# A change to a kernel

A Trainium2 kernel in raw Bass. Each change is traced through the code before it is run; then its result is given, and at the end why.

## The inputs

The reference program's inputs, by name, type and shape:

~~~text
L0_attn_hidden_states: float32 [8, 1024, 256]
L0_attn_norm_w: float32 [256]
L0_attn_norm_b: float32 [256]
L0_attn_in_proj_w: float32 [256, 1024]
L0_attn_conv_w: float32 [512, 4]
L0_attn_conv_b: float32 [512]
L0_attn_x_proj_w: float32 [512, 96]
L0_attn_dt_proj_w: float32 [64, 512]
L0_attn_dt_proj_b: float32 [512]
L0_attn_A_log: float32 [512, 16]
L0_attn_D_param: float32 [512]
L0_attn_out_proj_w: float32 [512, 256]
L0_ffn_w_gate: float32 [704, 256]
L0_ffn_w_up: float32 [704, 256]
L0_ffn_w_down: float32 [256, 704]
~~~

## The kernel

This version passes the check below. Parts that the changes do not touch are left out, as marked.

~~~python
from contextlib import ExitStack
import concourse.bass as bass
from concourse import mybir
ALU = mybir.AluOpType
ACT = mybir.ActivationFunctionType
AX_X = mybir.AxisListType.X
F32 = mybir.dt.float32
BF16 = mybir.dt.bfloat16
I32 = mybir.dt.int32
P = 128
EPS = 1e-5
QBLOCK = 16
MAGIC = 1.5 * 2.0**22
EXPONENT = 0x7F800000
BELOW_ONE = 1.0 - 2.0**-23
KNEE = 2.0**22 * 77.0 / 64.0
ROOT = (0.17 * 2.0**22) ** 0.5
def span(eng, step, first, last, body, base):
    lo = body
    rounds = (last - body - lo) // body
    for i in range(first, lo):
        step(i, base + i)
    with eng.Fori(0, rounds) as it:
        for j in range(body):
            step(lo + j, it * body + (base + lo + j))
    for i in range(lo + rounds * body, last):
        step(i, base + i)
def blocks(ap):
    return ap.rearrange("p (n b) -> p n b", b=QBLOCK)
def spread(ap):
    return ap.unsqueeze(2).to_broadcast([ap.shape[0], ap.shape[1], QBLOCK])
class Alloc:
    def __init__(self, nc, ctx, prefix):
        self.nc, self.ctx, self.prefix = nc, ctx, prefix
    def sb(self, name, shape, dt=F32):
        return self.ctx.enter_context(self.nc.sbuf_tensor(self.prefix + name, shape, dt))
    def ps(self, name, shape, dt=F32):
        return self.ctx.enter_context(self.nc.psum_tensor(self.prefix + "ps_" + name, shape, dt))
    def sem(self, name):
        return self.nc.alloc_semaphore(name=self.prefix + name)
CHUNKS = 4
SLOTS = 16
NCH = 8
NST = 16
TAPS = 4
RANK = 64
QT = 256
RING = 8
class MixerConstants:
    def __init__(self, a, D, DI, XP):
        KD = D // P
# ... lines 52 to 72 left out
def prepare(nc, ctx, block, pst, w_gate, w_up, w_down, ident, wgu, wd, wgu_out, wd_out, stored, const, norm_w,
            norm_b, in_proj_w, conv_w, conv_b, x_proj_w, dt_proj_w, dt_proj_b, A_log, D_param, out_proj_w):
    F, D = w_gate.shape
    RG = 88
    NG = F // RG
    ND = D // P
    KD = -(-F // P)
    LASTK = F - (KD - 1) * P
    DI = conv_w.shape[0]
    a = Alloc(nc, ctx, "prep_")
    raw = [a.sb("gate", [RG, NG * D]), a.sb("up", [RG, NG * D]), a.sb("down", [P, ND * F])]
    xn = [a.sb(f"scaled{w}", r.shape) for w, r in enumerate(raw)]
    e = [a.sb(f"binade{w}", r.shape) for w, r in enumerate(raw)]
# ... lines 86 to 112 left out
    for s in range(ND):
        for k in range(KD):
            c = min(P, F - k * P)
            turns.append((2, raw[2][:, s * F + k * P:s * F + k * P + c], P, c,
                          wd[0:c, k, s * P:(s + 1) * P]))
    @block.sync
    def _(sp):
# ... lines 120 to 140 left out
    def _(pool):
        nc.gpsimd.memset(ident[:, :], 0.0).then_inc(ident_zero, 1)
        pool.wait_ge(ident_zero, 1)
        nc.gpsimd.affine_select(out=ident[:, :], in_=ident[:, :], compare_op=ALU.not_equal, fill=1.0,
                                base=0, pattern=[[-1, P]], channel_multiplier=1).then_inc(ident_done, 1)
        G = nc.gpsimd
        def divide(w):
            pool.wait_ge(scales_done, w + 1)
            G.tensor_tensor(blocks(xn[w][:, :]), blocks(raw[w][:, :]), spread(recip[w][:, :]), ALU.mult)\
             .then_inc(divided, 1)
# ... lines 151 to 153 left out
        def then(ins):
            steps[0] += 1
            ins.then_inc(const_step, 1)
            pool.wait_ge(const_step, steps[0])
# ... lines 158 to 180 left out
    def _(dve):
        steps = [0]
        def then(ins):
            steps[0] += 1
            ins.then_inc(dve_step, 1)
            dve.wait_ge(dve_step, steps[0])
        def block_scales(w):
            m, s, r = amax[w], scale[w], recip[w]
            dve.wait_ge(loaded[w], 16)
            then(nc.vector.tensor_reduce(m[:, :], blocks(raw[w][:, :]), AX_X, ALU.max,
                                         apply_absolute_value=True))
            then(nc.vector.tensor_scalar(s[:, :], m[:, :], 1.0 / 6.0, 1e-12, ALU.mult, ALU.max))
            then(nc.vector.reciprocal(r[:, :], s[:, :]))
            nc.vector.tensor_scalar(r[:, :], r[:, :], BELOW_ONE, None, ALU.mult).then_inc(scales_done, 1)
        def to_grid(w):
            xs, es = xn[w][:, :], e[w][:, :]
            dve.wait_ge(divided, w + 1)
            then(nc.vector.tensor_scalar(es.bitcast(I32), xs.bitcast(I32), EXPONENT, None, ALU.bitwise_and))
            then(nc.vector.tensor_scalar(es, es, 1.0, None, ALU.max))
            then(nc.vector.scalar_tensor_tensor(xs, es, MAGIC, xs, ALU.mult, ALU.add))
            then(nc.vector.scalar_tensor_tensor(xs, es, MAGIC, xs, ALU.mult, ALU.subtract, reverse1=True))
            nc.vector.tensor_tensor(blocks(raw[w][:, :]), blocks(xs), spread(scale[w][:, :]), ALU.mult)\
              .then_inc(quantised, 1)
# ... lines 204 to 207 left out
        dve.wait_ge(ident_done, 1)
        nc.vector.tensor_reduce(red8[:, :], ident[:, :].rearrange("p (n d) -> p d n", d=NCH), AX_X, ALU.add)\
          .then_inc(red8_done, 1)
        to_grid(1)
        to_grid(2)
    @block.tensor
    def _(pe):
        pe.wait_ge(ident_done, 1)
        for n, (w, src, rows, cols, dst) in enumerate(turns):
            pe.wait_ge(quantised, w + 1)
            if n >= 2:
                pe.wait_ge(kept, n - 1)
            nc.tensor.transpose(pst[0:cols, n % 2, 0:rows], src, ident[0:rows, 0:rows]).then_inc(turned, 1)
        pe.wait_ge(alog_sorted, 1)
        pe.wait_ge(kept, len(turns) - 1)
        nc.tensor.transpose(pst[:, len(turns) % 2, 0:DI // NCH], alog_nd[:, :], ident[0:DI // NCH, 0:DI // NCH])\
          .then_inc(alog_turned, 1)
    @block.scalar
    def _(act):
        for n, (w, src, rows, cols, dst) in enumerate(turns):
            if w == 1 and turns[n - 1][0] == 0:
                act.wait_ge(ident_done, 1)
                act.wait_ge(mixer_loaded, mixer_loads)
                nc.scalar.activation(alog_nd[:, :].rearrange("g (n d) -> g n d", d=NCH),
                                     alog[:, :].rearrange("g (d n) -> g n d", d=NCH), ACT.Copy)\
                  .then_inc(alog_sorted, 1)
                for c in range(CHUNKS):
                    nc.scalar.activation(const.d_diag[:, c, :], ident[:, :], ACT.Copy, scale=const.dpar[:, c:c + 1])
                    for t in range(TAPS):
                        nc.scalar.activation(const.conv_diag[:, c, t, :], ident[:, :], ACT.Copy,
                                             scale=const.cw[:, c, t:t + 1])
            act.wait_ge(turned, n + 1)
            nc.scalar.activation(dst, pst[0:cols, n % 2, 0:rows], ACT.Copy).then_inc(kept, 1)
        act.wait_ge(alog_turned, 1)
        nc.scalar.activation(const.aneg[:, :], pst[:, len(turns) % 2, 0:DI // NCH], ACT.Exp).then_inc(alog_exp, 1)
        act.wait_ge(alog_exp, 1)
        nc.scalar.activation(const.aneg[:, :], const.aneg[:, :], ACT.Copy, scale=-1.0)
        act.wait_ge(kept, len(turns))
        act.dma_start(wgu_out, wgu[:, :, :]).then_inc(stored, 16)
        act.dma_start(wd_out[:, 0:KD - 1, :], wd[:, 0:KD - 1, :]).then_inc(stored, 16)
        act.dma_start(wd_out[0:LASTK, KD - 1, :], wd[0:LASTK, KD - 1, :]).then_inc(stored, 16)
    return alog_exp, 1
class FfnSignals:
    def __init__(self, a):
# ... lines 252 to 270 left out
        self.x_turned = a.sem("x_turned")
        self.xT_kept = a.sem("xT_kept")
        self.gate_up_done = a.sem("gate_up_done")
        self.silu_done = a.sem("silu_done")
        self.h_done = a.sem("h_done")
        self.hm_done = a.sem("hm_done")
        self.hs_done = a.sem("hs_done")
        self.hrc_done = a.sem("hrc_done")
        self.hr_done = a.sem("hr_done")
        self.hn_done = a.sem("hn_done")
        self.hk_done = a.sem("hk_done")
        self.hmagic_done = a.sem("hmagic_done")
        self.hround_done = a.sem("hround_done")
        self.hq_done = a.sem("hq_done")
        self.h_turned = a.sem("h_turned")
        self.hT_kept = a.sem("hT_kept")
        self.down_done = a.sem("down_done")
        self.y_done = a.sem("y_done")
        self.y_stored = [a.sem(f"y_stored{r}") for r in range(2)]
def ffn(nc, ctx, block, ps_turned, call, sig, src, dst, ident, wgu, wd,
        prepared=None, stored=None, wgu_in=None, wd_in=None):
    T, D = src.shape[0] // (2 * P), src.shape[1]
    F = wgu.shape[2] // 2
    NX, NH = D // QBLOCK, F // QBLOCK
    KX, KH = D // P, -(-F // P)
    LASTK = F - (KH - 1) * P
    base = call * T
    a = Alloc(nc, ctx, f"ffn{call + 1}_")
    x = a.sb("x", [P, 8, 2, D])
    stats = a.sb("stats", [P, 2, 6])
    mv = a.sb("mv", [P, 2, 2, 2])
    rstd = a.sb("rstd", [P, 2, 2])
    shift = a.sb("shift", [P, 2, 2])
    mhalf = a.sb("minus_half", [P, 2])
    minus = a.sb("minus_one", [P, 2])
    eps = a.sb("eps", [P, 2])
    xn = a.sb("xn", [P, 2, 2 * D])
    xt = a.sb("x_scaled", [P, 2 * D])
    xk = a.sb("x_square", [P, 2 * D], BF16)
    xm = a.sb("x_amax", [P, 2 * NX])
    xs = a.sb("x_scale", [P, 2, 2 * NX])
    xr = a.sb("x_recip", [P, 2 * NX])
    xq = a.sb("xq", [P, 2, 2 * D])
    xT = a.sb("xT", [P, 2, 2 * D])
    sg = a.sb("silu_gate", [P, 2, F])
    h = a.sb("h", [P, 2, 2 * F])
    hn = a.sb("h_scaled", [P, 2, 2 * F])
    hk = a.sb("h_square", [P, 2 * F], BF16)
    hm = a.sb("h_amax", [P, 2 * NH])
    hs = a.sb("h_scale", [P, 4, 2 * NH])
    hr = a.sb("h_recip", [P, 2 * NH])
    hq = a.sb("hq", [P, 2, 2 * F])
    hT = a.sb("hT", [P, 2, KH * P])
    y = a.sb("y", [P, 2, 2, D])
    psG = a.ps("gate_up", [P, 1536])
    psT = ps_turned[:, :, :].rearrange("p a b -> p (a b)")
    psH, psX = psT[:, 0:KH * P], psT[:, KH * P:KH * P + D]
    psD = a.ps("down", [P, 2, D])
    V = nc.vector
    def on(j, i, off):
        return j + off >= 0 and (not isinstance(i, int) or j + off < T)
    def load_count(t, tj):
        return 16 * (t // 8 + 1) if isinstance(t, int) else (t - tj % 8) * 2 + 16
    def store_count(t, tj):
        return 16 * (t // 2 + 1) if isinstance(t, int) else (t - tj % 2) * 8 + 16
    @block.sync
    def _(sp):
        def pair(dram, t):
            return dram[bass.ds(t * (2 * P), 2 * P), :].rearrange("(t p) d -> p t d", p=P)
        def step(j, i):
            if on(j, i, -2):
                sp.wait_ge(sig.y_done, i * 2 - 2)
            if on(j, i, 6):
                sp.dma_start(x[:, (j + 6) % 8, :, :], pair(src, i + (6 - base))).then_inc(sig.x_loaded[(j + 6) % 8], 16)
            if on(j, i, -2):
                sp.dma_start(pair(dst, i - (base + 2)), y[:, j % 2, :, :]).then_inc(sig.y_stored[j % 2], 16)
        step(-6, base - 6)
        step(-5, base - 5)
        if wgu_in is not None:
            sp.dma_start(wgu[:, :, :], wgu_in).then_inc(sig.w_loaded, 16)
            sp.dma_start(wd[:, 0:KH - 1, :], wd_in[:, 0:KH - 1, :]).then_inc(sig.w_loaded, 16)
            sp.dma_start(wd[0:LASTK, KH - 1, :], wd_in[0:LASTK, KH - 1, :]).then_inc(sig.w_loaded, 16)
        span(sp, step, -4, T + 2, 8, base)
        for r in range(2):
            sp.wait_ge(sig.y_stored[r], 16 * (T // 2) * (call + 1))
        if stored is not None:
            sp.wait_ge(stored, 48)
    @block.vector
    def _(dve):
        V.memset(eps[:, :], EPS)
        V.memset(minus[:, :], -1.0)
        V.memset(mhalf[:, :], -0.5).then_inc(sig.const_set, 1)
        def gated(t, j, i):
            dve.wait_ge(sig.silu_done, i * 2 + (t + 1))
            if t == 0 and on(j, i, -2):
                dve.wait_ge(sig.hn_done, i - 1)
            V.tensor_tensor(h[:, j % 2, t * F:(t + 1) * F], sg[:, t, :], psG[:, F:2 * F], ALU.mult)\
             .then_inc(sig.h_done, 1)
        def result(t, j, i):
            dve.wait_ge(sig.down_done, i * 2 + (t - 3))
            if t == 0 and on(j, i, -4):
                dve.wait_ge(sig.y_stored[j % 2], store_count(i - 4, j - 4))
            V.scalar_tensor_tensor(y[:, j % 2, t, :], psD[:, t, :], 0.5, x[:, (j - 2) % 8, t, :],
                                   ALU.mult, ALU.add).then_inc(sig.y_done, 1)
        def step(j, i):
            X1, X2, S, H, L, Y = (on(j, i, off) for off in (1, 2, 4, 0, -1, -2))
            s2, l2 = j % 2, (j - 1) % 2
            if H:
                gated(0, j, i)
            if S:
                dve.wait_ge(sig.x_loaded[(j + 4) % 8], load_count(i + 4, j + 4))
                if on(j, i, 3):
                    dve.wait_ge(sig.mv_done, i + 4)
                for t in range(2):
                    ins = V.bn_stats(stats[:, t, :], x[:, (j + 4) % 8, t, :])
                ins.then_inc(sig.stats_done, 1)
            if X1:
                dve.wait_ge(sig.xk_done, i + 2)
                if S:
                    dve.wait_ge(sig.stats_done, i + 5)
                    if on(j, i, 2):
                        dve.wait_ge(sig.shift_done, i + 3)
                V.scalar_tensor_tensor(xt[:, :], xk[:, :], KNEE, xt[:, :], ALU.add, ALU.add).then_inc(sig.xmagic_done, 1)
            if S:
                if not X1:
                    dve.wait_ge(sig.stats_done, i + 5)
                    if on(j, i, 2):
                        dve.wait_ge(sig.shift_done, i + 3)
                for t in range(2):
                    ins = V.bn_aggr(mv[:, j % 2, t, :], stats[:, t, :])
                ins.then_inc(sig.mv_done, 1)
            if X1:
                dve.wait_ge(sig.xmagic_done, i + 2)
                V.scalar_tensor_tensor(xt[:, :], xk[:, :], KNEE, xt[:, :], ALU.add, ALU.subtract, reverse1=True)\
                 .then_inc(sig.xround_done, 1)
                dve.wait_ge(sig.xround_done, i + 2)
                if on(j, i, -1):
                    dve.wait_ge(sig.x_turned, i * 2)
                V.tensor_tensor(blocks(xq[:, (j + 1) % 2, :]), blocks(xt[:, :]), spread(xs[:, (j + 1) % 2, :]),
                                ALU.mult).then_inc(sig.xq_done, 1)
            if Y:
                result(0, j, i)
            if L:
                dve.wait_ge(sig.hk_done, i)
                V.scalar_tensor_tensor(hn[:, l2, :], hk[:, :], KNEE, hn[:, l2, :], ALU.add, ALU.add)\
                 .then_inc(sig.hmagic_done, 1)
                dve.wait_ge(sig.hmagic_done, i)
                V.scalar_tensor_tensor(hn[:, l2, :], hk[:, :], KNEE, hn[:, l2, :], ALU.add, ALU.subtract, reverse1=True)\
                 .then_inc(sig.hround_done, 1)
            if H:
                gated(1, j, i)
            if X2:
                dve.wait_ge(sig.xn_done, i + 3)
                V.tensor_reduce(xm[:, :], blocks(xn[:, s2, :]), AX_X, ALU.max,
                                apply_absolute_value=True).then_inc(sig.xm_done, 1)
                dve.wait_ge(sig.xm_done, i + 3)
                V.tensor_scalar(xs[:, s2, :], xm[:, :], 1.0 / 6.0, 1e-12, ALU.mult, ALU.max)\
                 .then_inc(sig.xs_done, 1)
# ... lines 429 to 438 left out
                V.reciprocal(hr[:, :], hs[:, j % 4, :]).then_inc(sig.hrc_done, 1)
            if Y:
                result(1, j, i)
            if X2:
                dve.wait_ge(sig.xr_done, i + 3)
                if on(j, i, 1):
                    dve.wait_ge(sig.xq_done, i + 2)
                V.tensor_tensor(blocks(xt[:, :]), blocks(xn[:, s2, :]), spread(xr[:, :]), ALU.mult)\
                 .then_inc(sig.xt_done, 1)
        span(dve, step, -4, T + 2, 8, base)
    @block.gpsimd
    def _(pool):
        G = nc.gpsimd
        def step(j, i):
            if on(j, i, 4):
                m, r, f = mv[:, j % 2, :, :], rstd[:, j % 2, :], shift[:, j % 2, :]
                pool.wait_ge(sig.mv_done, i + 5)
                G.tensor_tensor(m[:, :, 1], m[:, :, 1], eps[:, :], ALU.add).then_inc(sig.var_eps, 1)
                pool.wait_ge(sig.var_eps, i + 5)
                if on(j, i, 2):
                    pool.wait_ge(sig.xn_done, i + 3)
                G.tensor_tensor(r, m[:, :, 1], mhalf[:, :], ALU.pow).then_inc(sig.rstd_done, 1)
                pool.wait_ge(sig.rstd_done, i + 5)
                G.tensor_tensor(f, m[:, :, 0], r, ALU.mult).then_inc(sig.mean_scaled, 1)
                pool.wait_ge(sig.mean_scaled, i + 5)
                G.tensor_tensor(f, f, minus[:, :], ALU.mult).then_inc(sig.shift_done, 1)
            if on(j, i, -1):
                l2 = (j - 1) % 2
                pool.wait_ge(sig.hround_done, i)
                if on(j, i, -3):
                    pool.wait_ge(sig.h_turned, i * 2 - 4)
                G.tensor_tensor(blocks(hq[:, l2, :]), blocks(hn[:, l2, :]), spread(hs[:, (j - 1) % 4, :]),
                                ALU.mult).then_inc(sig.hq_done, 1)
            if on(j, i, 0):
                pool.wait_ge(sig.hr_done, i + 1)
                if on(j, i, -2):
                    pool.wait_ge(sig.hq_done, i - 1)
                G.tensor_tensor(blocks(hn[:, j % 2, :]), blocks(h[:, j % 2, :]), spread(hr[:, :]),
                                ALU.mult).then_inc(sig.hn_done, 1)
        pool.wait_ge(sig.const_set, call + 1)
        span(pool, step, -4, T + 1, 8, base)
    @block.scalar
    def _(act):
        A = nc.scalar
        def keep_h(t, j, i):
            act.wait_ge(sig.h_turned, i * 2 + (t - 3))
            if on(j, i, -3):
                act.wait_ge(sig.down_done, i * 2 + (t - 5))
            A.activation(hT[:, t, 0:(KH - 1) * P], psH[:, 0:(KH - 1) * P], ACT.Copy)
            A.activation(hT[0:LASTK, t, (KH - 1) * P:KH * P],
                         psH[0:LASTK, (KH - 1) * P:KH * P], ACT.Copy).then_inc(sig.hT_kept, 1)
        def keep_x(t, j, i):
            act.wait_ge(sig.x_turned, i * 2 + (t + 3))
            if t == 0 and on(j, i, -1):
                act.wait_ge(sig.gate_up_done, i * 2)
            A.activation(xT[:, (j + 1) % 2, t * D:(t + 1) * D], psX, ACT.Copy).then_inc(sig.xT_kept, 1)
        def silu(t, j, i):
            act.wait_ge(sig.gate_up_done, i * 2 + (t + 1))
            A.activation(sg[:, t, :], psG[:, 0:F], ACT.Silu).then_inc(sig.silu_done, 1)
        def step(j, i):
            if on(j, i, 1):
                act.wait_ge(sig.xt_done, i + 2)
                if on(j, i, 0):
                    act.wait_ge(sig.xround_done, i + 1)
                A.activation(xk[:, :], xt[:, :], ACT.Square, scale=ROOT).then_inc(sig.xk_done, 1)
            if on(j, i, -2):
                keep_h(0, j, i)
            if on(j, i, 0):
                silu(0, j, i)
            if on(j, i, -1):
                act.wait_ge(sig.hn_done, i)
                if on(j, i, -2):
                    act.wait_ge(sig.hround_done, i - 1)
                A.activation(hk[:, :], hn[:, (j - 1) % 2, :], ACT.Square, scale=ROOT).then_inc(sig.hk_done, 1)
            if on(j, i, 3):
                s2 = (j + 3) % 2
                act.wait_ge(sig.shift_done, i + 4)
                if on(j, i, 1):
                    act.wait_ge(sig.xt_done, i + 2)
                for t in range(2):
                    ins = A.activation(xn[:, s2, t * D:(t + 1) * D], x[:, (j + 3) % 8, t, :], ACT.Identity,
                                       bias=shift[:, s2, t:t + 1], scale=rstd[:, s2, t:t + 1])
                ins.then_inc(sig.xn_done, 1)
            if on(j, i, 1):
                keep_x(0, j, i)
            if on(j, i, -2):
                keep_h(1, j, i)
            if on(j, i, 0):
                silu(1, j, i)
            if on(j, i, 1):
                keep_x(1, j, i)
            if on(j, i, 2):
                act.wait_ge(sig.xrc_done, i + 3)
                A.activation(xr[:, :], xr[:, :], ACT.Copy, scale=BELOW_ONE).then_inc(sig.xr_done, 1)
            if on(j, i, 0):
                act.wait_ge(sig.hrc_done, i + 1)
                A.activation(hr[:, :], hr[:, :], ACT.Copy, scale=BELOW_ONE).then_inc(sig.hr_done, 1)
        span(act, step, -3, T + 2, 8, base)
    @block.tensor
    def _(pe):
        M = nc.tensor.matmul
        def gate_up(t, j, i, part):
            if part == 0:
                if j == 0 and t == 0 and wgu_in is not None:
                    pe.wait_ge(sig.w_loaded, 48)
                if j == 0 and t == 0 and prepared is not None:
                    pe.wait_ge(*prepared)
                pe.wait_ge(sig.xT_kept, i * 2 + (t + 1))
                if t == 1 or on(j, i, -1):
                    pe.wait_ge(sig.h_done, i * 2 + t)
            for lo in ((0, 512), (1024,))[part]:
                hi = min(lo + 512, 2 * F)
                for k in range(KX):
                    ins = M(psG[:, lo:hi], xT[:, j % 2, (t * KX + k) * P:(t * KX + k + 1) * P],
                            wgu[:, k, lo:hi], start=(k == 0), stop=(k == KX - 1))
            if part == 1:
                ins.then_inc(sig.gate_up_done, 1)
        def turn_h(t, j, i):
            if t == 0:
                pe.wait_ge(sig.hq_done, i - 1)
            if t == 1 or on(j, i, -3):
                pe.wait_ge(sig.hT_kept, i * 2 + (t - 4))
            if t == 1 and on(j, i, 1):
                pe.wait_ge(sig.xT_kept, i * 2 + 3)
            if t == 0 and on(j, i, 0):
                pe.wait_ge(sig.xT_kept, i * 2 + 2)
            for k in range(KH):
                c = min(P, F - k * P)
                ins = nc.tensor.transpose(psH[0:c, k * P:(k + 1) * P],
                                          hq[:, j % 2, t * F + k * P:t * F + k * P + c], ident[:, :])
            ins.then_inc(sig.h_turned, 1)
        def turn_x(t, j, i):
            if t == 0:
                pe.wait_ge(sig.xq_done, i + 2)
            if t == 1 or on(j, i, 0):
                pe.wait_ge(sig.xT_kept, i * 2 + (t + 2))
            if on(j, i, -2):
                pe.wait_ge(sig.hT_kept, i * 2 + (t - 3))
            for k in range(KX):
                n = t * KX + k
                ins = nc.tensor.transpose(psX[:, k * P:(k + 1) * P], xq[:, (j + 1) % 2, n * P:(n + 1) * P], ident[:, :])
            ins.then_inc(sig.x_turned, 1)
        def down(t, j, i):
            pe.wait_ge(sig.hT_kept, i * 2 + (t - 3))
            if t == 1 or on(j, i, -3):
                pe.wait_ge(sig.y_done, i * 2 + (t - 4))
            for k in range(KH):
                c = min(P, F - k * P)
                ins = M(psD[:, t, 0:D], hT[0:c, t, k * P:(k + 1) * P], wd[0:c, k, :],
                        start=(k == 0), stop=(k == KH - 1))
            ins.then_inc(sig.down_done, 1)
        def step(j, i):
            for t in range(2):
                if on(j, i, 0):
                    gate_up(t, j, i, 0)
                if on(j, i, -2):
                    turn_h(t, j, i)
                if on(j, i, 0):
                    gate_up(t, j, i, 1)
                if on(j, i, -2):
                    down(t, j, i)
                if on(j, i, 1):
                    turn_x(t, j, i)
        span(pe, step, -1, T + 2, 8, base)
JOBS = [(0, "D", 2), (0, "D", 3), (1, "Z", 0), (2, "Z", 1), (7, "O", 0), (8, "T", 0), (9, "O", 1), (10, "P", 0),
        (10, "O", 2), (11, "P", 1), (12, "O", 3), (13, "C", 0), (14, "C", 1), (14, "D", 4), (15, "T", 1),
        (16, "C", 2), (17, "D", 5), (17, "C", 3), (18, "P", 2), (19, "P", 3), (20, "C", 4), (21, "X", 0),
        (21, "C", 5), (22, "C", 6), (24, "C", 7), (25, "T", 2), (25, "Z", 2), (26, "Z", 3), (27, "P", 4),
        (28, "X", 1), (29, "P", 5), (30, "C", 8), (32, "D", 6), (32, "C", 9), (33, "D", 7), (35, "C", 10),
        (35, "C", 11), (36, "T", 3), (36, "Z", 4), (37, "Z", 5), (39, "P", 6), (40, "X", 2), (40, "P", 7),
        (41, "C", 12), (42, "C", 13), (44, "C", 14), (45, "C", 15), (47, "X", 3), (48, "B", 0), (48, "B", 1),
        (49, "D", 0), (49, "D", 1), (50, "B", 2), (50, "B", 3), (55, "Z", 6), (56, "Z", 7)]
PER_BATCH = {"T": 4, "P": 8, "C": 16, "X": 4, "B": 4, "D": 8, "Z": 8, "O": 4}
SILU_SLOTS = {19: 0, 26: 1, 37: 2, 45: 3}
NORM_SLOTS = {3: 0, 8: 1, 16: 2, 26: 3}
LOAD_SLOTS = {0: (0, 1), 10: (2,), 18: (3,)}
LOG, ADD, SCALE = 2, 3, 4
CAST1, REST1, CAST2, CAST3 = 6, 7, 8, 9
SPREAD = 6
RES_SLOT = 40
SPREADS = 8
LATER = (0, 0, 0, 1)
STORE_SLOTS = {slot + 2: k for slot, kind, k in JOBS if kind == "O"}
GATE = 4
LEAD = 2
QUAD = 6
def round_jobs(r, n_batches, full):
    out = []
    for slot, kind, k in JOBS:
        rel = {"O": -1, "Z": 0}.get(kind, 1)
        if kind == "D" and k >= 2:
            rel = 0
        if not full:
            b = r + rel
            if b < 0 or b >= n_batches:
                continue
        out.append((slot, kind, rel, k))
    return out
def mixer(nc, src, dst, ident, B, const):
    N, D = src.shape
    L = N // B
    DI = CHUNKS * P
    XP = const.w_x.shape[2]
    KD = D // P
    SEL = 3 * 32
    with ExitStack() as ctx:
        a = Alloc(nc, ctx, "mix_")
        u = a.sb("u", [P, 2, CHUNKS, L])
        hnT = a.sb("hnT", [P, 2, KD, L])
        xp = a.sb("xp", [XP, 2, L])
        bc = a.sb("bc", [P, 2, 2, L])
        xin = a.sb("xin", [P, CHUNKS, TAPS - 1 + QT])
        xtok = a.sb("x_tokens", [P, 2, 2, D])
        stats = a.sb("stats", [P, 2, 6])
        mv = a.sb("mean_var", [P, 2, 2])
        vtwice = a.sb("var_twice", [P, 2])
        rstd = a.sb("rstd", [P, 2])
        shift = a.sb("shift", [P, 2])
# ... lines 657 to 663 left out
        xres = a.sb("x_residual", [P, 4, 2, D])
        ps_du = a.ps("du", [P, 2, 1024])
        ps_y = a.ps("y", [P, 1024])
        ps_job = a.ps("job", [P, 2, 512])
        delta_dram = nc.dram_tensor("delta_rows", [2, DI, L], F32, kind="Internal").ap()
        S = a.sem
# ... lines 670 to 690 left out
        def rounds(eng, program):
            pairs = (B - 2) // 2
            for r in range(-1, 1):
                program(r, r, False)
            if pairs > 0:
                with eng.Fori(0, pairs) as it:
                    for k in range(2):
                        program(1 + k, it * 2 + (1 + k), True)
            for r in range(1 + 2 * pairs, B + 1):
                program(r, r, False)
        def job_list(r, full):
            before = []
            if r > -1:
                before = [(s, k, rel - 1, n) for s, k, rel, n in round_jobs(r - 1, B, False)]
            mine = round_jobs(r, B, full)
            both = before + mine
            start = len(before)
            assert start % 2 == 0
            return [(s, k, rel, n, (m % 2), both[start + m - 2][1:] if start + m >= 2 else None)
                    for m, (s, k, rel, n) in enumerate(mine)]
        def nth(kind, b, n):
            return b * PER_BATCH[kind] + (n + 1)
        def core(r, full):
            return full or 0 <= r < B
        def ahead(r, R, slot, by):
            return (r, R, slot + by) if slot + by < 64 else (r + 1, R + 1, slot + by - 64)
        def chunk_turn(b, cc):
            return b * 2 + (cc // 2 if cc % 2 == 0 else (cc + 1) // 2)
        def chunk(b, c):
            return b * CHUNKS + (c + 1)
        @block.sync
        def _(sy):
            def load_tokens(b, q, first):
                if not first:
                    sy.wait_ge(made["T"], b * 4 + (q - 1))
                sy.dma_start(xtok[:, q % 2, :, :],
                             src[bass.ds(b * L + q * QT, QT), :].rearrange("(t p) d -> p t d", p=P))\
                  .then_inc(x_in[q % 2], 16)
            def restack(r, c, s):
                sy.wait_ge([cast1, cast2, cast3][s], chunk(r, c))
                for q in range(4):
                    sy.dma_start(stack[32 * s:32 * s + 32, c % 2, q, :], parts[32 * q:32 * q + 32, s, :])\
                      .then_inc(stacked[c % 2], 16)
            def keep_delta(b, par, c):
                sy.wait_ge(delta_done, chunk(b, c))
                sy.dma_start(delta_dram[par, c * P:(c + 1) * P, :], delta[:, :]).then_inc(delta_kept, 16)
            def spread_delta(r, R, slot):
                c, s = divmod(slot, SLOTS)
                n = R * 64 + (slot + 1)
                if s == 0:
                    sy.wait_ge(delta_kept, 16 * chunk(R, c))
                elif slot >= SPREADS or r > 0:
                    sy.wait_ge(scan_done, n - SPREADS + (1 if s == SLOTS - 1 else 0))
                row = c * P + 32 * (s % 4) + 8 * (s // 4)
                sy.dma_start(da[:, slot % SPREADS, :],
                             delta_dram[r % 2, row:row + NCH, :].unsqueeze(0).to_broadcast([NST, NCH, L]))\
                  .then_inc(spread_in[slot % SPREADS], 16)
            def program(r, R, full):
                for slot in range(64):
                    if full or r + 1 < B:
                        for q in LOAD_SLOTS.get(slot, ()):
                            load_tokens(R + 1, q, r == -1 and q < 2)
                    c, s = divmod(slot, SLOTS)
                    if (c < 3 and core(r, full)) or (c == 3 and (full or r + 1 < B)):
                        b, rb, cc = (R, r, c + 1) if c < 3 else (R + 1, r + 1, 0)
                        if s - LATER[c] == SCALE:
# ... lines 757 to 767 left out
        def _(pool):
            G = nc.gpsimd
# ... lines 770 to 783 left out
            def program(r, R, full):
                nxt = full or r + 1 < B
                for slot in range(64):
                    c, s = divmod(slot, SLOTS)
# ... lines 788 to 795 left out
                    par = (r if c < 3 else r + 1) % 2
                    if (c < 3 and core(r, full)) or (c == 3 and nxt):
                        n = chunk(b, cc)
                        if s - LATER[c] == ADD:
# ... lines 800 to 814 left out
        def _(act):
            A = nc.scalar
            def take(r, full, R, kind, rel, n, bank):
# ... lines 818 to 823 left out
                if kind == "T":
# ... lines 825 to 830 left out
                    ins.then_inc(taken[kind], 1)
                elif kind == "P":
                    q, h = divmod(n, 2)
                    if h == 0 and q > 0:
                        act.wait_ge(made["C"], b * 16 + 4 * q)
                        A.activation(xin[:, :, 0:TAPS - 1], xin[:, :, QT:QT + TAPS - 1], ACT.Copy).then_inc(hist, 1)
                        act.wait_ge(hist, b * 3 + q)
                    elif h == 0:
                        if not (isinstance(b, int) and b == 0):
                            act.wait_ge(made["C"], b * 16)
                        A.activation(xin[:, :, 0:TAPS - 1], const.zeros[:, :, :], ACT.Copy)
                    A.activation(xin[:, 2 * h:2 * h + 2, TAPS - 1:], job.rearrange("p (c t) -> p c t", c=2),
                                 ACT.Copy).then_inc(taken[kind], 1)
                elif kind == "C":
                    q, c = divmod(n, 4)
                    if n == 0 and not (isinstance(b, int) and b < 2):
                        act.wait_ge(made["O"], (b - 1) * 4)
                    A.activation(u[:, par, c, q * QT:(q + 1) * QT], job[:, 0:QT], ACT.Identity,
                                 bias=const.cb[:, c:c + 1]).then_inc(taken[kind], 1)
                elif kind == "X":
                    A.activation(xp[:, par, n * QT:(n + 1) * QT], job[0:XP, 0:QT], ACT.Copy).then_inc(taken[kind], 1)
                elif kind == "B":
                    which, h = divmod(n, 2)
                    A.activation(bc[:, par, which, h * 512:(h + 1) * 512], job, ACT.Copy).then_inc(taken[kind], 1)
                elif kind == "D":
                    c, h = divmod(n, 2)
                    if h == 0 and not (isinstance(b, int) and b * CHUNKS + c == 0):
# ... lines 858 to 860 left out
                    A.activation(du[:, h * 512:(h + 1) * 512], job, ACT.Abs, bias=const.dtb[:, c:c + 1])\
                     .then_inc(taken[kind], 1)
                elif kind == "Z":
                    c, h = divmod(n, 2)
                    act.wait_ge(made[kind], done)
# ... lines 866 to 868 left out
            def load_residual(r, R, k):
                if r > 0:
                    act.wait_ge(out_stored[k], 16 * R)
                act.dma_start(xres[:, k, :, :],
                             src[bass.ds(R * L + k * QT, QT), :].rearrange("(t p) d -> p t d", p=P))\
                  .then_inc(res_in[k], 16)
            def program(r, R, full):
                nxt = full or r + 1 < B
                jobs = job_list(r, full)
                for slot in range(64):
# ... lines 879 to 890 left out
                    if core(rr, full):
# ... lines 892 to 894 left out
                        A.activation(da[:, at % SPREADS, :], da[:, at % SPREADS, :], ACT.Exp,
                                     scale=const.aneg[:, qi:qi + 1]).then_inc(exp_done, 1)
                    if (full or r >= 1) and slot in STORE_SLOTS:
                        k = STORE_SLOTS[slot]
                        act.wait_ge(taken["O"], nth("O", R - 1, k))
# ... lines 900 to 904 left out
                    b, cc = (R, c + 1) if c < 3 else (R + 1, 0)
                    if (c < 3 and core(r, full)) or (c == 3 and nxt):
                        n = chunk(b, cc)
                        if s - LATER[c] == LOG:
# ... lines 909 to 912 left out
                        if s - LATER[c] == CAST1:
                            act.wait_ge(du_done, n)
                            if full or r > -1:
                                act.wait_ge(stacked[(cc + 1) % 2], 16 * 12 * chunk_turn(b, cc))
                            A.activation(parts[:, 0, :], du[:, :], ACT.Copy).then_inc(cast1, 1)
                        if s - LATER[c] == CAST2:
                            act.wait_ge(rest1, n)
                            A.activation(parts[:, 1, :], du[:, :], ACT.Copy).then_inc(cast2, 1)
                    if any(k == "Z" and sl == slot and n % 2 for sl, k, _, n, _, _ in jobs):
                        for sl, kind, rel, n, bank, _ in jobs:
# ... lines 923 to 931 left out
        def _(dve):
            V = nc.vector
            def scan(r, R, slot):
                n = R * 64 + (slot + 1)
                dve.wait_ge(exp_done, n)
                dve.wait_ge(dbu_done, n)
                if slot >= 8 or r > 0:
                    dve.wait_ge(y_made, R * 16 + (slot - 8) // 4 + 1)
                V.tensor_tensor_scan(w[:, slot % RING, :], da[:, slot % SPREADS, :], ps_du[:, slot % 2, :], 0.0,
                                     ALU.mult, ALU.add).then_inc(scan_done, 1)
            def program(r, R, full):
                nxt = full or r + 1 < B
                for slot in range(64):
                    c, s = divmod(slot, SLOTS)
                    if core(r, full):
# ... lines 947 to 954 left out
                        V.tensor_tensor(ps_du[:, slot % 2, :], ps_du[:, slot % 2, :], bc[:, r % 2, 0, :], ALU.mult)\
                         .then_inc(dbu_done, 1)
                    gated = core(r, full) if c > 0 else (full or r >= 1)
                    b, cc = (R, c - 1) if c > 0 else (R - 1, 3)
                    par = (r if c > 0 else r - 1) % 2
# ... lines 960 to 990 left out
            rounds(dve, program)
        @block.tensor
        def _(pe):
            M = nc.tensor.matmul
            def make(r, R, kind, rel, n, bank):
# ... lines 996 to 998 left out
                if kind == "T":
                    pe.wait_ge(normed, b * 4 + (n + 1))
                    for k in range(KD):
                        for t in range(2):
                            ins = nc.tensor.transpose(job[:, (2 * k + t) * P:(2 * k + t + 1) * P],
                                                      xtok[:, n % 2, t, k * P:(k + 1) * P], ident[:, :])
                elif kind == "P":
                    q, h = divmod(n, 2)
                    pe.wait_ge(taken["T"], b * 4 + (q + 1))
                    for c in range(2):
                        for k in range(KD):
                            ins = M(job[:, c * QT:(c + 1) * QT],
                                    const.w_in[:, k, (2 * h + c) * P:(2 * h + c + 1) * P],
                                    hnT[:, par, k, q * QT:(q + 1) * QT], start=(k == 0), stop=(k == KD - 1))
                elif kind == "C":
                    q, c = divmod(n, 4)
                    pe.wait_ge(taken["P"], b * 8 + (2 * q + 2))
                    for t in range(TAPS):
                        ins = M(job[:, 0:QT], const.conv_diag[:, c, t, :], xin[:, c, t:t + QT],
                                start=(t == 0), stop=(t == TAPS - 1))
                elif kind == "X":
                    pe.wait_ge(silu_u, b * 4 + (n + 1))
                    for c in range(CHUNKS):
                        ins = M(job[0:XP, 0:QT], const.w_x[:, c, :], u[:, par, c, n * QT:(n + 1) * QT],
                                start=(c == 0), stop=(c == CHUNKS - 1))
                elif kind == "B":
                    which, h = divmod(n, 2)
                    pe.wait_ge(taken["X"], b * 4 + 4)
                    ins = M(job, const.sel_bc[RANK:RANK + 2 * NST, which, :],
                            xp[RANK:RANK + 2 * NST, par, h * 512:(h + 1) * 512], start=True, stop=True)
                elif kind == "D":
                    c, h = divmod(n, 2)
                    pe.wait_ge(taken["X"], b * 4 + 4)
                    ins = M(job, const.w_dt[:, c * P:(c + 1) * P], xp[0:RANK, par, h * 512:(h + 1) * 512],
                            start=True, stop=True)
                elif kind == "Z":
                    c, h = divmod(n, 2)
                    pe.wait_ge(taken["T"], b * 4 + 4)
                    for k in range(KD):
                        ins = M(job, const.w_in[:, k, DI + c * P:DI + (c + 1) * P],
                                hnT[:, par, k, h * 512:(h + 1) * 512], start=(k == 0), stop=(k == KD - 1))
                elif kind == "O":
                    pe.wait_ge(yg_done, b * 4 + 4)
                    for t in range(2):
# ... lines 1043 to 1046 left out
            def sum_quad(r, R, m, h):
                c, i = divmod(m, 4)
                y = ps_y[:, h * 512:(h + 1) * 512]
                if i == 0 and h == 0 and (m > 0 or r > 0):
                    pe.wait_ge(yg_done, R * 4 + c)
                if h == 0:
# ... lines 1053 to 1062 left out
            def replicate(r, R, slot):
                c, s = divmod(slot, SLOTS)
                i, q = divmod(s, 4)
                if s == 0:
                    pe.wait_ge(stacked[c % 2], 16 * 12 * (R * 2 + (c // 2 + 1)))
                if slot > 1 or r > 0:
                    pe.wait_ge(scan_done, R * 64 + (slot - 1))
                for h in range(2):
                    ins = M(ps_du[:, slot % 2, h * 512:(h + 1) * 512], const.sel[0:SEL, i, :],
                            stack[:, c % 2, q, h * 512:(h + 1) * 512], start=True, stop=True)
                ins.then_inc(rep_du, 1)
            def program(r, R, full):
                jobs = job_list(r, full)
                for slot in range(64):
# ... lines 1077 to 1081 left out
                    for h in range(2):
                        m, late = divmod(slot - QUAD - h, 4)
                        if late == 0 and m >= 0 and core(r, full):
                            sum_quad(r, R, m, h)
                        if slot == QUAD + h - 4 and (full or r >= 1):
                            sum_quad(r - 1, R - 1, 15, h)
                    for sl, kind, rel, n, bank, prev in jobs:
# ... lines 1089 to 1094 left out
def macaron_kernel(nc, hidden, norm_w, norm_b, in_proj_w, conv_w, conv_b, x_proj_w, dt_proj_w, dt_proj_b,
                   A_log, D_param, out_proj_w, w_gate, w_up, w_down, out):
    B, L, D = hidden.shape
    F = w_gate.shape[0]
    tokens = hidden.rearrange("b l d -> (b l) d")
    result = out.rearrange("b l d -> (b l) d")
    after_ffn1 = nc.dram_tensor("after_ffn1", [B * L, D], F32, kind="Internal").ap()
    after_mixer = nc.dram_tensor("after_mixer", [B * L, D], F32, kind="Internal").ap()
    with ExitStack() as ctx:
        a = Alloc(nc, ctx, "")
        ident = a.sb("ident", [P, P])
        const = MixerConstants(Alloc(nc, ctx, "mix_"), D, conv_w.shape[0], x_proj_w.shape[1])
        sig = FfnSignals(Alloc(nc, ctx, "ffn_"))
        shapes = [P, D // P, 2 * F], [P, -(-F // P), D]
        wgu_fp4 = nc.dram_tensor("w_gate_up_fp4", shapes[0], F32, kind="Internal").ap()
        wd_fp4 = nc.dram_tensor("w_down_fp4", shapes[1], F32, kind="Internal").ap()
        with ExitStack() as of_ffn1:
            b = Alloc(nc, of_ffn1, "ffn1_")
            wgu, wd, stored = b.sb("w_gate_up", shapes[0]), b.sb("w_down", shapes[1]), b.sem("weights_stored")
            ps_turned = b.ps("turned", [P, 2, 512])
            block = of_ffn1.enter_context(nc.Block())
            prepared = prepare(nc, of_ffn1, block, ps_turned, w_gate, w_up, w_down, ident, wgu, wd, wgu_fp4,
                               wd_fp4, stored, const, norm_w, norm_b, in_proj_w, conv_w, conv_b, x_proj_w,
                               dt_proj_w, dt_proj_b, A_log, D_param, out_proj_w)
            ffn(nc, of_ffn1, block, ps_turned, 0, sig, tokens, after_ffn1, ident, wgu, wd, prepared, stored)
        mixer(nc, after_ffn1, after_mixer, ident, B, const)
        with ExitStack() as of_ffn2:
            b = Alloc(nc, of_ffn2, "ffn2_")
            wgu, wd = b.sb("w_gate_up", shapes[0]), b.sb("w_down", shapes[1])
            ps_turned = b.ps("turned", [P, 2, 512])
            block = of_ffn2.enter_context(nc.Block())
            ffn(nc, of_ffn2, block, ps_turned, 1, sig, after_mixer, result, ident, wgu, wd, None, None, wgu_fp4, wd_fp4)
_INS = ["L0_attn_hidden_states", "L0_attn_norm_w", "L0_attn_norm_b", "L0_attn_in_proj_w", "L0_attn_conv_w",
        "L0_attn_conv_b", "L0_attn_x_proj_w", "L0_attn_dt_proj_w", "L0_attn_dt_proj_b", "L0_attn_A_log",
        "L0_attn_D_param", "L0_attn_out_proj_w", "L0_ffn_w_gate", "L0_ffn_w_up", "L0_ffn_w_down"]
def kernel(**inputs):
# ... lines 1131 to 1137 left out
    for name in _INS:
        a = _np.ascontiguousarray(inputs[name])
        arrays[f"in_{name}_dram"] = a
        args.append(nc.dram_tensor(f"in_{name}_dram", a.shape, _mybir.dt.from_np(a.dtype), kind="ExternalInput").ap())
    shape = inputs["L0_attn_hidden_states"].shape
    args.append(nc.dram_tensor("out_0_dram", shape, _mybir.dt.float32, kind="ExternalOutput").ap())
# ... lines 1144 to 1147 left out
~~~

## The check

Each version is built for the chip and then run in the instruction-level simulator with its race detector on. The run must end, and the outputs must be finite and agree with the reference within bounds. A version can fail by a data race, a semaphore race, a deadlock, NaN or inf, wrong values, a read of memory that it has not written, or a refusal by the build. The simulator fills memory that was never written with NaN and refuses most reads of bytes that still belong to an earlier tile.

## Change 1, to the kernel above

~~~diff
--- before.py
+++ after.py
@@ -324,8 +324,9 @@
     y = a.sb("y", [P, 2, 2, D])
     psG = a.ps("gate_up", [P, 1536])
     psT = ps_turned[:, :, :].rearrange("p a b -> p (a b)")
-    psH, psX = psT[:, 0:KH * P], psT[:, KH * P:KH * P + D]
-    psD = a.ps("down", [P, 2, D])
+    psDX = a.ps("down", [P, 2, D])
+    psH, psD = psT[:, 0:KH * P], psDX[:, 0, :]
+    psX = [psDX[:, 1, :], psT[:, KH * P:KH * P + D]]
     V = nc.vector
     def on(j, i, off):
         return j + off >= 0 and (not isinstance(i, int) or j + off < T)
@@ -370,7 +371,7 @@
             dve.wait_ge(sig.down_done, i * 2 + (t - 3))
             if t == 0 and on(j, i, -4):
                 dve.wait_ge(sig.y_stored[j % 2], store_count(i - 4, j - 4))
-            V.scalar_tensor_tensor(y[:, j % 2, t, :], psD[:, t, :], 0.5, x[:, (j - 2) % 8, t, :],
+            V.scalar_tensor_tensor(y[:, j % 2, t, :], psD, 0.5, x[:, (j - 2) % 8, t, :],
                                    ALU.mult, ALU.add).then_inc(sig.y_done, 1)
         def step(j, i):
             X1, X2, S, H, L, Y = (on(j, i, off) for off in (1, 2, 4, 0, -1, -2))
@@ -491,7 +492,7 @@
             act.wait_ge(sig.x_turned, i * 2 + (t + 3))
             if t == 0 and on(j, i, -1):
                 act.wait_ge(sig.gate_up_done, i * 2)
-            A.activation(xT[:, (j + 1) % 2, t * D:(t + 1) * D], psX, ACT.Copy).then_inc(sig.xT_kept, 1)
+            A.activation(xT[:, (j + 1) % 2, t * D:(t + 1) * D], psX[t], ACT.Copy).then_inc(sig.xT_kept, 1)
         def silu(t, j, i):
             act.wait_ge(sig.gate_up_done, i * 2 + (t + 1))
             A.activation(sg[:, t, :], psG[:, 0:F], ACT.Silu).then_inc(sig.silu_done, 1)
@@ -558,8 +559,6 @@
                 pe.wait_ge(sig.hq_done, i - 1)
             if t == 1 or on(j, i, -3):
                 pe.wait_ge(sig.hT_kept, i * 2 + (t - 4))
-            if t == 1 and on(j, i, 1):
-                pe.wait_ge(sig.xT_kept, i * 2 + 3)
             if t == 0 and on(j, i, 0):
                 pe.wait_ge(sig.xT_kept, i * 2 + 2)
             for k in range(KH):
@@ -570,35 +569,40 @@
         def turn_x(t, j, i):
             if t == 0:
                 pe.wait_ge(sig.xq_done, i + 2)
-            if t == 1 or on(j, i, 0):
-                pe.wait_ge(sig.xT_kept, i * 2 + (t + 2))
-            if on(j, i, -2):
-                pe.wait_ge(sig.hT_kept, i * 2 + (t - 3))
+                if on(j, i, -2):
+                    pe.wait_ge(sig.y_done, i * 2 - 3)
+            elif on(j, i, -2):
+                pe.wait_ge(sig.hT_kept, i * 2 - 2)
             for k in range(KX):
                 n = t * KX + k
-                ins = nc.tensor.transpose(psX[:, k * P:(k + 1) * P], xq[:, (j + 1) % 2, n * P:(n + 1) * P], ident[:, :])
+                ins = nc.tensor.transpose(psX[t][:, k * P:(k + 1) * P], xq[:, (j + 1) % 2, n * P:(n + 1) * P],
+                                          ident[:, :])
             ins.then_inc(sig.x_turned, 1)
         def down(t, j, i):
             pe.wait_ge(sig.hT_kept, i * 2 + (t - 3))
-            if t == 1 or on(j, i, -3):
+            if on(j, i, -3) or (t == 1 and on(j, i, -2)):
                 pe.wait_ge(sig.y_done, i * 2 + (t - 4))
+            if t == 1 and on(j, i, 1):
+                pe.wait_ge(sig.xT_kept, i * 2 + 3)
             for k in range(KH):
                 c = min(P, F - k * P)
-                ins = M(psD[:, t, 0:D], hT[0:c, t, k * P:(k + 1) * P], wd[0:c, k, :],
+                ins = M(psD, hT[0:c, t, k * P:(k + 1) * P], wd[0:c, k, :],
                         start=(k == 0), stop=(k == KH - 1))
             ins.then_inc(sig.down_done, 1)
         def step(j, i):
             for t in range(2):
                 if on(j, i, 0):
                     gate_up(t, j, i, 0)
+                if t == 1 and on(j, i, 1):
+                    turn_x(0, j, i)
                 if on(j, i, -2):
                     turn_h(t, j, i)
                 if on(j, i, 0):
                     gate_up(t, j, i, 1)
                 if on(j, i, -2):
                     down(t, j, i)
-                if on(j, i, 1):
-                    turn_x(t, j, i)
+                if t == 1 and on(j, i, 1):
+                    turn_x(1, j, i)
         span(pe, step, -1, T + 2, 8, base)
 JOBS = [(0, "D", 2), (0, "D", 3), (1, "Z", 0), (2, "Z", 1), (7, "O", 0), (8, "T", 0), (9, "O", 1), (10, "P", 0),
         (10, "O", 2), (11, "P", 1), (12, "O", 3), (13, "C", 0), (14, "C", 1), (14, "D", 4), (15, "T", 1),
~~~

### Trace

1. Diff, in order.
- Buffers: `psD` shrinks from two halves to `psDX[:, 0, :]`. `psX` becomes a pair: `psDX[:, 1, :]` in the down bank, and the old `psT[:, KH*P:KH*P+D]`.
- `result`: both t read the same `psD`.
- `keep_x`: reads `psX[t]`.
- `turn_h`: loses the t=1 wait `xT_kept >= 2i+3`.
- `turn_x`: loses its `xT_kept` waits; t=0 gains `y_done >= 2i-3`; t=1 keeps `hT_kept >= 2i-2`.
- `down`: the `y_done` condition is rewritten, t=1 gains `xT_kept >= 2i+3`, and the output is `psD`.
- PE `step`: `turn_x(0)` moves into t=1 before `turn_h(1)`; `turn_x(1)` stays last.

2. Shapes and banks. The job tile of 512 columns holding (2k+t)*P points to D = 256, KX = 2. F = 704 fits the 88-row groups and the gate/up tile, giving KH = 6. `psH` is then columns 0..767 of `psT`, bank T0 and half of T1. `psX[1]` is columns 768..1023 in T1. `psDX` is [128, 2, 256] fp32, 2048 bytes, one bank (call it D), the same allocation as before. `psX[0]` is its columns 256..511. Each `psX[t]` slice is [128, 128], a legal fp32 transpose output, and `psD` is 256 columns in one bank. PSUM use is unchanged.

3. Counts after each operation of step i, derived from one increment per call:
- `turn_x(t)`: `x_turned` = 2i+3+t; `keep_x(t)`: `xT_kept` = 2i+3+t.
- `turn_h(t)`, `keep_h(t)`, `down(t)` and `result(t)` leave their semaphores at 2i-3+t.
- `gate_up(t)`: 2i+1+t.
Each of these semaphores has one producing engine, so a threshold names one event. The same i includes `base`, so call 2 continues the counts.

4. The new PE order in a full step is gu(0,0), turn_h(0), gu(0,1), down(0), gu(1,0), turn_x(0), turn_h(1), gu(1,1), down(1), turn_x(1). Bank D now has PE, DVE and ACT users. The Trainium skill's PSUM page says two engines on one bank and quadrant collide even at disjoint columns, reads included, so every pair needs an order.

5. `down(0)` in bank D: could it meet `keep_x(0, i-1)` on ACT? That read ends at `xT_kept` 2i+1. `gate_up(0, part 0)` earlier on PE waits `xT_kept, i*2 + (t+1)` = 2i+1. At i = 2 that is 5, exactly `keep_x(0)` of step 1. Could it meet `result(1, i-1)`? That is `y_done` 2i-4, which `down(0)` awaits for j >= 3; at j = 2 there is no earlier result. Both close.

6. `turn_x(0)` in bank D: could it meet `result(0, i)`? Its new wait is `y_done >= 2i-3`, the very count of that result; at i = 2 it is 1. For j = -1, 0, 1 no result exists. The earlier `keep_x(0, i-1)` is covered by gate_up(0) of this step for j >= 0, and does not exist at j = -1.

7. `down(1)` overwrites `psD`, so it needs `result(0, i)` finished: `on(j,i,-3) or (t == 1 and on(j,i,-2))` holds at every call with t=1, and waits 2i-3. It also shares the bank with `keep_x(0, i)`: the added `xT_kept >= 2i+3` is that count. At step T-1 `on(+1)` is false, and no keep_x runs there; the last `keep_x(0)`, step T-2, has count 2T-1, awaited by gate_up(0) of T-1.

8. DVE against ACT in bank D: `result(0,i)` ends before `turn_x(0,i)`, hence before `keep_x(0,i)`. `result(1,i)` starts after `down(1,i)`, which waited for `keep_x(0,i)`. The next `turn_x(0,i+1)` waits 2i-1, above `result(1,i)` = 2i-2. So no two readers overlap.

9. Bank T1 after the removals. Does `turn_h(1)` without its `xT_kept` wait meet `keep_x`? `psX[0]` has left T1, and `psX[1]` of step i is written later. `keep_x(1, i-1)` = 2i+2 is awaited by `turn_h(0)` under `on(0)`, and by gate_up(1, part 0). At i = T the last, 2T, was awaited in step T-1. `keep_h(0)` is awaited through `hT_kept >= 2i-3`.
`turn_x(1)` needs `keep_x(1, i-1)`: gate_up(1) awaited 2i+2. It needs `keep_h(1, i)`: `hT_kept >= 2i-2`, exactly. At j = 0, 1 there is no keep_h. Next, `turn_h(0, i+1)` waits 2i+4, `keep_x(1, i)`.

10. Does the new position of `turn_x(0)` create a cycle? It waits for this step's `xq` and for `result(0)`. DVE order is gated(0), X1 work, result(0), then hk work, gated(1). X1 needs `xk_done`, ACT's first operation, and `x_turned >= 2i`, from step i-1. `result(0)` needs `down(0)`, already issued on PE. gated(1) needs gate_up(1) part 1, but it follows `result(0)` on DVE, so PE is released first.

11. `down(1)` waits for `keep_x(0)`. After xk, ACT before it has keep_h(0), silu(0), hk, xn. These need turn_h(0), gu(0), `hn_done` i, `hround_done` i-1, `shift_done` and `xt_done` i+2. The last two DVE/Pool items belong to step i-1 or to the early part of the chain: `shift_done` i+4 is the pair handled by Pool in step i-1. Its own `x_turned` 2i+3 is issued earlier on PE. `turn_x(1)` waits `keep_h(1)`, which needs turn_h(1), already issued, and `down_done` 2i-4. No back edge.

12. Source buffers. Does moving turn_x(0) disturb `xq`? It still awaits `xq_done` i+2, and `turn_x(1)` follows on PE. DVE reuses the slot only after `x_turned >= 2i`, both turns of the pair two earlier. `xT` reuse still rests on `gate_up_done >= 2i` in `keep_x(0)`. Unchanged in count.

13. Written bits. The PSUM page says a starting matmul clears the bits of the whole bank in its quadrants, not the data. Each `down` group is issued wholly between transposes, so no open group in D loses bits; its k=0 has `start=True`. turn_x(0) sits between gu(1,0) and gu(1,1), whose groups are in the three `psG` banks and closed per 512 columns. `psX[1]` is evacuated before `turn_h` writes T1. No partial sum is lost.

14. Start and tail. At j = -1 PE runs turn_x(0), turn_x(1), with no old users in D. In call 1 the T1 bank was used by `prepare`; PE reaches it after `xq_done` 1, which depends on ACT's xn and xk, queued after the prepare reads (FIFO on ScalarE), with `kept` and `alog_exp` behind them as before. Steps T and T+1 have no turn_x; `down(1)` waits only y_done. Loop-body `i` makes all conditions true, correct for j between 8 and the tail.

15. Weighing: the riskiest access is `down(1)` and DVE's `result(1)` in the bank where ACT reads `psX[0]`; it is closed by `pe.wait_ge(sig.xT_kept, i * 2 + 3)`. The other side is closed by `pe.wait_ge(sig.y_done, i * 2 - 3)`. No cycle, lost bit or illegal operand emerged. The forecast is a pass.

Verdict before the run: it passes the check (chance of passing: 92 in 100).

### Result

The version passed the check. It also gave the right result on a Trainium2 chip.

## Why change 1 passed

A near version failed with a data race:

~~~text
PsumBankConflict: PSUM bank conflict (core 0): PE WRITE(ffn1_ps_turned) and the earlier Activation READ(ffn1_ps_turned) both use PSUM bank 1, partitions 0-31, and nothing orders them: the earlier instruction is Activation instruction #98 and engine PE is only synchronized with Activation instructions through #97.
Prior Instruction I-2399 : ACT Activation wait:S[ffn_x_turned]>=6 out=[dt.float32@ffn1_xT_set+256:[[1024, 128], [1, 256]]] in=[dt.float32@ffn1_ps_turned_set+768:[[1024, 128], [1, 256]], 0, 1, 0] func=ActivationFunctionType.Copy  update:S[ffn_xT_kept]++1
[cut]
~~~

From that version to this one:

~~~diff
--- before.py
+++ after.py
@@ -560,4 +560,6 @@
             if t == 1 or on(j, i, -3):
                 pe.wait_ge(sig.hT_kept, i * 2 + (t - 4))
+            if t == 0 and on(j, i, 0):
+                pe.wait_ge(sig.xT_kept, i * 2 + 2)
             for k in range(KH):
                 c = min(P, F - k * P)
~~~

The most fragile place is `psT` bank 1. It holds `psH` columns 512 to 767 beside `psX[1]`, columns 768 to 1023. ACT reads `psX[1]` in `keep_x(1)` while PE's next step heads for `turn_h(0)`.

Change 1 drops the t=1 wait there but keeps `if t == 0 and on(j, i, 0): pe.wait_ge(sig.xT_kept, i * 2 + 2)`. `keep_x(1)` of step i-1 raises `xT_kept` to 2i+2, so the wait names exactly that read. The earlier wait in `gate_up(0)` asks only for 2i+1.

The near version lacks the kept line. Its message shows an ACT read at `ffn1_ps_turned` +768, waiting for `ffn_x_turned` 6: `keep_x(1)` at i=1, which brings `xT_kept` to 6. The message names a PE write to `ffn1_ps_turned`, but the record of that instruction is cut. It is likely `turn_h(0)` at i=2, where `gate_up(0)` had awaited only 5. Its `h_done` wait for 4 implies `silu(1)` of i=1, likely the ACT #97 named.

The t=1 wait could go because the t=0 half moved to `psDX`. There, `y_done >= 2i-3` and `xT_kept >= 2i+3`, together with the two waits of step 5, keep PE, DVE and ACT apart. The PSUM page states the rule: two engines on one bank and quadrant at once collide, even at disjoint columns. The message applies it.

The trace in hindsight. Step 9 decided it for bank 1: it names the `turn_h(0)` wait, 2i+2, as the one covering `keep_x(1)` of the step before. Steps 5 to 8 cover the shared down bank.

Step 10 is false in "`x_turned >= 2i`, from step i-1": `turn_x(1)` of step i-2 gives 2i, while step i-1 ends at 2i+2. The wait is older still, so no cycle follows.

Step 14 is false in "`down(1)` waits only y_done": it also waits for `hT_kept` 2i-2.

Step 2 took F = 704. The message's +768 offset and width 256 confirm KH = 6 and D = 256. The runs settle that the moved `turn_x(0)` causes no deadlock.

To carry over. When one half of a PSUM double use moves to another bank and waits are dropped, list for each bank the last read by the other engine and match its exact count to a remaining wait before the next write; a neighbouring wait one count lower does not cover it.
